# A change to a kernel

A Trainium2 kernel in raw Bass. Each change is traced through the code before it is run; then its result is given, and at the end why.

## The inputs

From the reference program:

~~~python
kernel_name = 'mk_gnn_ffn_d1_gnn_r8_3f4dca'
~~~

The reference program's inputs, by name, type and shape:

~~~text
x: float32 [6250, 256]
src: int32 [100000]
dst: int32 [100000]
L0_gnn_W: float32 [4, 256, 64]
L0_gnn_attn: float32 [4, 128]
L0_gnn_W_out: float32 [256, 256]
L0_ffn_router_w: float32 [8, 256]
L0_ffn_w1: float32 [8, 256, 256]
L0_ffn_b1: float32 [8, 256]
L0_ffn_w2: float32 [8, 256, 256]
L0_ffn_b2: float32 [8, 256]
~~~

## The kernel

This version passes the check below. Parts that the changes do not touch are left out, as marked.

~~~python
from contextlib import ExitStack
import concourse.bass as bass
from concourse import mybir
F32 = mybir.dt.float32
F32R = mybir.dt.float32r
BF16 = mybir.dt.bfloat16
I32 = mybir.dt.int32
U32 = mybir.dt.uint32
ALU = mybir.AluOpType
ACT = mybir.ActivationFunctionType
AX = mybir.AxisListType.X
ENG = mybir.EngineType
P = 128
# ... lines 14 to 16 left out
BT = 16
def gnn_ffn_kernel(nc, x, src, dst, W, attn, W_out, rw, w1, b1, w2, b2, out):
    N, D = x.shape
    E = src.shape[0]
    H, _, DH = W.shape
    NE = rw.shape[0]
    KC = D // P
    HW = DH + 1
    ROW = H * HW
    WIDE = ROW + H
    NB = N // Q
# ... lines 28 to 30 left out
    TILES = (E + (P - 1) * NB) // P
    NBAT = -(-max(TILES, (E + P * NB) // P) // BT)
    NTS = NBAT * BT
    G = -(-(NTS + 1) // P)
    GT = G * P
    QUADS = BT // 4
    RING = 3
    AB = 3
# ... lines 39 to 52 left out
    table = internal("table", (N, ROW))
# ... lines 54 to 59 left out
    with ExitStack() as ctx:
# ... lines 61 to 70 left out
        acc = sb("acc", [P, NB, ROW])
# ... lines 72 to 81 left out
        with ExitStack() as st:
            def s1(name, shape, dt=F32):
                return st.enter_context(nc.sbuf_tensor(name, shape, dt))
# ... lines 85 to 92 left out
            w1raw = s1("w1raw", [P, NE, KC, D])
            rwr = s1("rwr", [NE, D])
            CB_ = 10
            NCK = NB // CB_
            stat = s1("stat", [P, NB, 6])
            mv = s1("mv", [P, NB, 2])
            sd = s1("sd", [P, NB])
            rstd = s1("rstd", [P, NB])
            xnT = s1("xnT", [P, 2, KC, Q])
            hrow = s1("hrow", [P, 4, ROW])
            dN = s1("dN", [P, NB, H])
            dR = s1("dR", [P, NB, H])
            firstI = s1("firstI", [NCH, 1], I32)
            firstF = s1("firstF", [NCH, 1])
            diag1 = s1("diag1", [NCH, NCH])
            bval = s1("bval", [NB, 1])
            onesP = s1("onesP", [P, P])
            cmp1 = s1("cmp1", [NB, NCH])
            cnt = s1("cnt", [NB, 1])
            chF = s1("chF", [NB, 1])
            chI = s1("chI", [NB, 1], I32)
            drowI = s1("drowI", [NB, CH], I32)
            drowF = s1("drowF", [NB, CH])
            cnt2 = s1("cnt2", [NB, 1])
            offF = s1("offF", [NB, 1])
            diag2 = s1("diag2", [NB, NB])
            offR = s1("offR", [P, NB + 1])
            iota0, iota1, nR, cR, scP, pex, dev, eqR, tR, tN, wR, onesR = (
                s1(n, [P, NB]) for n in ("iota0", "iota1", "nR", "cR", "scP", "pex", "dev", "eqR", "tR", "tN", "wR", "onesR"))
            nI = s1("nI", [P, NB], I32)
            mx, r0, r0b, pr0 = (s1(n, [P, 1]) for n in ("mx", "r0", "r0b", "pr0"))
            rotF = s1("rotF", [P, GROUPS * 4])
            iotaG = s1("iotaG", [P, GROUPS * 4])
            rotB = s1("rotB", [P, GROUPS * 4])
            tauC = s1("tauC", [P, G])
# ... lines 128 to 134 stand in the diff
            winF = s1("winF", [P, G, P + 2])
            srcW = s1("srcW", [P, G, P], I32)
            srcF = s1("srcF", [P, G, P])
            rel = s1("rel", [P, G, P])
            relb = s1("relb", [P, G, P], BF16)
            flg = s1("flg", [P, G, P + 1])
            cont, single, contn = (s1(n, [P, G]) for n in ("cont", "single", "contn"))
            vals = s1("vals", [P, G, 9])
            rows = s1("rows", [9, GT])
            rowsI = s1("rowsI", [9, GT], I32)
            padI = s1("padI", [1, 3, P + 2], I32)
            (pads, setup, ident_ok, first_ld, pad_cp, ld_w, ld_r, ld_ffn, ld_w1, dv, d1, m1, ch_ok, drow_ld, d2, m2, e0_ok, dwin_ld,
             swin_ld, st_ok, sd_in, sd_out, rs_ok, xn_ok, w_ok, tr, trc, pr, prc, dN_ok, relT, relTc, srcT, srcTc, valT, valTc, rwT,
             idx_st, sel_ok) = (sem(n) for n in (
                "pads setup ident_ok first_ld pad_cp ld_w ld_r ld_ffn ld_w1 dv d1 m1 ch_ok drow_ld d2 m2 e0_ok dwin_ld "
                "swin_ld st_ok sd_in sd_out rs_ok xn_ok w_ok tr trc pr prc dN_ok relT relTc srcT srcTc valT valTc rwT "
                "idx_st sel_ok").split())
            ld_x = [sem(f"ld_x{c}") for c in range(NCK)]
            row_st = [sem(f"row_st{u}") for u in range(2)]
            xv = x.rearrange("(b p) d -> p b d", p=Q)
            tv = table.rearrange("(b p) w -> p b w", p=Q)
            SPLIT = 112
            def load_x(eng, c):
                b0 = c * CB_
                eng.dma_start(xall[0:SPLIT, b0:b0 + CB_, :], xv[0:SPLIT, b0:b0 + CB_, :]).then_inc(ld_x[c], 16)
                eng.dma_start(xall[SPLIT:Q, b0:b0 + CB_, :], xv[SPLIT:Q, b0:b0 + CB_, :]).then_inc(ld_x[c], 16)
            RELAT, SRCAT, VALAT = 36, 39, 42
            with nc.Block() as block:
                @block.sync
                def _(sp):
                    with nc.allow_non_contiguous_dma(reason="first edge of each chunk"):
                        sp.dma_start(firstI[:, :], dst.rearrange("(c e) -> c e", e=CH)[:, 0:1]).then_inc(first_ld, 16)
                    load_x(sp, 0)
                    load_x(sp, 2)
                    sp.dma_start(dstP[1:E + 1, :].rearrange("(a b) o -> a (b o)", a=16), dst.rearrange("(a b) -> a b", a=16)).then_inc(pad_cp, 16)
# ... lines 170 to 202 left out
                def _(pool):
# ... lines 204 to 214 left out
                    gp.iota(tauC[:], pattern=[[P, G]], base=0, channel_multiplier=1, **imp).then_inc(setup, 1)
                    gp.iota(tau1[:], pattern=[[P, G]], base=1, channel_multiplier=1, **imp).then_inc(setup, 1)
                    gp.iota(tauE[:], pattern=[[P * P, G]], base=-E, channel_multiplier=P, **imp).then_inc(setup, 1)
# ... lines 218 to 220 left out
                    gp.memset(offR[:, NB:NB + 1], float(E)).then_inc(setup, 1)
# ... lines 222 to 226 left out
                    pool.indirect_dma_start(out=drowI[:, :], out_offset=None, in_=dst.rearrange("(c e) -> c e", e=CH),
                                            in_offset=bass.IndirectOffsetOnAxis(ap=chI[:, 0:1], axis=0)).then_inc(drow_ld, 16)
# ... lines 229 to 237 left out
                    for g in range(G):
                        pool.indirect_dma_start(out=win[:, g, :], out_offset=None, in_=dstP[:, :],
                                                in_offset=bass.IndirectOffsetOnAxis(ap=e0I[:, g:g + 1], axis=0)).then_inc(dwin_ld, 16)
                    normal(2)
                    for g in range(G):
                        pool.indirect_dma_start(out=srcW[:, g, :], out_offset=None, in_=srcP[:, :],
                                                in_offset=bass.IndirectOffsetOnAxis(ap=e0I[:, g:g + 1], axis=0)).then_inc(swin_ld, 16)
                    normal(3)
                    normal(4)
                    pool.wait_ge(swin_ld, 16 * G)
                @block.vector
                def _(dve):
                    v = nc.vector
                    n_dv = [0]
                    def link(ins):
                        n_dv[0] += 1
                        ins.then_inc(dv, 1)
                        dve.wait_ge(dv, n_dv[0])
# ... lines 256 to 274 left out
                    for s in range(2):
                        link(v.tensor_tensor(wprod[:, :, :, :], wraw[:, :, :, :],
                                             attb[:, :, s * DH:(s + 1) * DH].unsqueeze(1).to_broadcast([P, KC, H, DH]), ALU.mult))
                        o = wcat[:, :, 0:ROW].rearrange("p c (h w) -> p c h w", h=H)[:, :, :, DH] if s == 0 else wcat[:, :, ROW:WIDE]
                        link(v.tensor_reduce(o, wprod[:, :, :, :], AX, ALU.add))
                    for k in range(KC):
                        link(v.tensor_copy(wcat[:, k, 0:ROW].rearrange("p (h w) -> p h w", h=H)[:, :, 0:DH], wraw[:, k]))
# ... lines 282 to 312 left out
                    link(v.scalar_tensor_tensor(offF[:, :], chF[:, :], float(CH), cnt2[:, :], ALU.mult, ALU.add))
# ... lines 314 to 317 left out
                    link(v.tensor_scalar(nI[:, :], nR[:, :], float(P - 1), None, ALU.add))
# ... lines 319 to 322 left out
                    total = scP[:, NB - 1:NB]
                    link(v.tensor_tensor(pex[:, :], scP[:, :], cR[:, :], ALU.subtract))
                    link(v.tensor_scalar(eqR[:, :], iota1[:, :], total, None, ALU.mult))
                    link(v.scalar_tensor_tensor(dev[:, :], scP[:, :], float(NB), eqR[:, :], ALU.mult, ALU.subtract))
                    link(v.tensor_reduce(mx[:, :], dev[:, :], AX, ALU.max))
                    link(v.scalar_tensor_tensor(eqR[:, :], dev[:, :], mx[:, 0:1], iota1[:, :], ALU.is_equal, ALU.mult))
                    link(v.tensor_reduce(r0[:, :], eqR[:, :], AX, ALU.max))
                    link(v.tensor_scalar(r0b[:, :], r0[:, :], float(NB), -float(NB), ALU.is_ge, ALU.mult))
                    link(v.tensor_tensor(r0[:, :], r0[:, :], r0b[:, :], ALU.add))
                    link(v.scalar_tensor_tensor(eqR[:, :], iota0[:, :], r0[:, 0:1], pex[:, :], ALU.is_equal, ALU.mult))
                    link(v.tensor_reduce(pr0[:, :], eqR[:, :], AX, ALU.add))
                    link(v.tensor_scalar(eqR[:, :], iota0[:, :], r0[:, 0:1], total, ALU.is_lt, ALU.mult))
                    link(v.scalar_tensor_tensor(tR[:, :], pex[:, :], pr0[:, 0:1], eqR[:, :], ALU.subtract, ALU.add))
                    link(v.tensor_tensor(tN[:, :], tR[:, :], cR[:, :], ALU.add))
                    link(v.scalar_tensor_tensor(wR[:, :], tR[:, :], -float(P), offR[:, 0:NB], ALU.mult, ALU.add))
                    tB = lambda a: a[:, :].unsqueeze(1).to_broadcast([P, G, NB])
                    cB = lambda a: a[:, :].unsqueeze(2).to_broadcast([P, G, NB])
                    link(v.tensor_tensor(le1[:, :, :], tB(tR), cB(tauC), ALU.is_le))
                    link(v.tensor_reduce(nle[:, :], le1[:, :, :], AX, ALU.add))
                    link(v.tensor_tensor(le2[:, :, :], tB(tN), cB(tauC), ALU.is_le))
                    link(v.tensor_tensor(le1[:, :, :], le1[:, :, :], le2[:, :, :], ALU.subtract))
                    link(v.tensor_reduce(inn[:, :], le1[:, :, :], AX, ALU.add))
                    link(v.tensor_tensor(le1[:, :, :], le1[:, :, :], tB(wR), ALU.mult))
                    link(v.tensor_reduce(ew[:, :], le1[:, :, :], AX, ALU.add))
                    link(v.tensor_tensor(e0[:, :], inn[:, :], tauE[:, :], ALU.mult))
                    link(v.tensor_tensor(e0[:, :], e0[:, :], ew[:, :], ALU.add))
                    link(v.tensor_scalar(e0[:, :], e0[:, :], float(E), float(E), ALU.add, ALU.min))
                    link(v.tensor_copy(e0I[:, :], e0[:, :]))
                    dve.sem_inc(e0_ok, 1)
                    stats(2)
                    norm(2)
                    link(v.tensor_tensor(le2[:, :, :], tB(tN), cB(tau1), ALU.is_equal))
                    link(v.tensor_reduce(lastT[:, :], le2[:, :, :], AX, ALU.add))
                    link(v.tensor_tensor(le2[:, :, :], tB(tR), cB(tauC), ALU.is_equal))
                    link(v.tensor_reduce(firstT[:, :], le2[:, :, :], AX, ALU.add))
                    link(v.tensor_scalar(jj[:, :], nle[:, :], -1.0, None, ALU.add))
# ... lines 359 to 366 stand in the diff
                        link(v.tensor_copy(blkb[:, :], jI[:, :]))
                        link(v.scalar_tensor_tensor(blkb[:, :], blkb[:, :], -3.0, bmod[:, :], ALU.mult, ALU.add))
                        link(v.tensor_scalar(vals[:, :, col], blkb[:, :], 512.0, None, ALU.mult))
                    link(v.tensor_scalar(vals[:, :, 6], blk[:, :], float(3 * H), None, ALU.mult))
                    link(v.scalar_tensor_tensor(blkb[:, :], jj[:, :], -float(NB), firstT[:, :], ALU.add, ALU.mult))
                    link(v.tensor_scalar(blkb[:, :], blkb[:, :], float(NB - 1), float(ROW), ALU.add, ALU.mult))
                    link(v.tensor_scalar(vals[:, :, 7], blkb[:, :], 0.0, None, ALU.max))
                    link(v.tensor_scalar(rotF[:, :], iotaG[:, :], r0[:, 0:1], None, ALU.add))
                    link(v.tensor_scalar(rotB[:, :], rotF[:, :], float(NB), -float(NB), ALU.is_ge, ALU.mult))
                    link(v.tensor_tensor(rotF[:, :], rotF[:, :], rotB[:, :], ALU.add))
                    link(v.tensor_scalar(rotF[:, :], rotF[:, :], float(NB - 1), float(Q), ALU.min, ALU.mult))
                    link(v.tensor_copy(rotI[:, :, :].rearrange("p g k -> p (g k)"), rotF[0:1, :]))
                    stats(3)
                    norm(3)
                    dve.wait_ge(dwin_ld, 16 * G)
                    link(v.tensor_copy(winF[:, :, :], win[:, :, :]))
                    link(v.tensor_scalar(blkb[:, :], blk[:, :], float(Q), None, ALU.mult))
                    link(v.tensor_tensor(rel[:, :, :], winF[:, :, 1:P + 1], blkb[:, :].unsqueeze(2).to_broadcast([P, G, P]), ALU.subtract))
                    link(v.tensor_scalar(rel[:, :, :], rel[:, :, :], 200.0, None, ALU.min))
                    link(v.tensor_copy(relb[:, :, :], rel[:, :, :]))
                    link(v.tensor_tensor(flg[:, :, 1:P], winF[:, :, 2:P + 1], winF[:, :, 1:P], ALU.not_equal))
                    link(v.memset(flg[:, :, 0:P + 1:P], 0.0))
                    link(v.tensor_scalar(flg[:, :, :], flg[:, :, :], -BIG, None, ALU.mult))
                    dve.sem_inc(st_ok, 1)
                    link(v.tensor_tensor(cont[:, :], winF[:, :, 0], winF[:, :, 1], ALU.is_equal))
                    link(v.tensor_tensor(single[:, :], winF[:, :, 1], winF[:, :, P], ALU.is_equal))
                    link(v.tensor_tensor(contn[:, :], winF[:, :, P], winF[:, :, P + 1], ALU.is_equal))
                    link(v.tensor_tensor(contn[:, :], contn[:, :], lastT[:, :], ALU.is_gt))
                    link(v.tensor_tensor(contn[:, :], contn[:, :], single[:, :], ALU.mult))
                    link(v.tensor_tensor(single[:, :], single[:, :], cont[:, :], ALU.mult))
                    for k, a in enumerate((cont, single, contn)):
                        link(v.tensor_scalar(vals[:, :, k], a[:, :], BIG, -BIG, ALU.mult, ALU.add))
                    link(v.tensor_copy(vals[:, :, 3], rel[:, :, 0]))
                    dve.wait_ge(swin_ld, 16 * G)
                    link(v.tensor_copy(srcF[:, :, :], srcW[:, :, :]))
                    dve.sem_inc(st_ok, 1)
# ... lines 403 to 433 left out
                def _(pe):
# ... lines 435 to 454 left out
                    def turns(a, n, done):
                        for g in range(G):
# ... lines 457 to 481 left out
                def _(act):
                    A = nc.scalar
# ... lines 484 to 490 left out
                    def root(c):
                        b0, b1_ = c * CB_, (c + 1) * CB_
                        act.wait_ge(sd_in, (c + 1) * CB_)
                        A.activation(sd[0:Q, b0:b1_], mv[0:Q, b0:b1_, 1], ACT.Sqrt, bias=eps_sb[0:Q, 0:1]).then_inc(sd_out, 1)
                    def copy_t(b):
# ... lines 496 to 498 left out
                        A.copy(xnT[:, b % 2].rearrange("p k n -> p (k n)"), bank[b % 2][:, 0:KC * Q]).then_inc(trc, 1)
                    def copy_h(b):
# ... lines 501 to 504 left out
                        A.copy(hrow[0:Q, b % 4, :], bank[2 + b % 3][0:Q, 0:ROW]).then_inc(prc, 1)
                        A.copy(dN[0:Q, b, :], bank[2 + b % 3][0:Q, ROW:WIDE]).then_inc(dN_ok, 1)
# ... lines 507 to 514 left out
        with ExitStack() as st:
# ... lines 516 to 519 left out
            agg_ps = st.enter_context(nc.psum_tensor("agg_ps", [P, AB, 512], F32))
            aggf = agg_ps[:, :, :].rearrange("p b c -> p (b c)")
# ... lines 522 to 532 left out
            ring = s2("ring", [P, RING * BT, ROW])
# ... lines 534 to 538 left out
            tabs = s2("tabs", [1, 3, 5, BT], I32)
# ... lines 540 to 577 left out
            S = {n: sem(n) for n in (
                "lk init am zr otc D e eT x1m X CC CBp rho rT arg sc al oh msg rs agg ev "
# ... lines 580 to 584 left out
            WHY = "worked out on the chip from a block number that is at most NB - 1"
            def loads(eng, ap, top_):
                return nc.values_load_multi_w_load_instructions(ap, engines=[eng], min_val=0, max_val=top_,
                                                                skip_runtime_bounds_check_because=WHY)[1]
# ... lines 589 to 598 left out
            with nc.Block() as block:
                @block.sync
                def _(sp):
                    def fetch(b):
# ... lines 603 to 608 left out
                        if b >= 3:
                            sp.wait_ge(S["agg"], BT * (b - 2))
                            sp.wait_ge(S["ev"], BT * (b - 2) - 1)
# ... lines 612 to 616 left out
                        sp.dma_start(tabs[0:1, b % 3], tab_d[:, t0:t0 + BT].unsqueeze(0)).then_inc(fld[r], 16)
                    def load_x(g):
# ... lines 619 to 621 left out
                        rows_ = loads(ENG.SP, rotI[0:1, g, :], (NB - 1) * Q)
                        for i in range(size(g)):
                            sp.dma_start(y[0:Q, u, i, :], x[bass.ds(rows_[i], Q), :]).then_inc(x_ld[u], 16)
                    def store_y(g):
                        u = g % 2
                        sp.wait_ge(S["ya"], YC(g, NE - 1, size(g) - 1))
                        rows_ = loads(ENG.SP, rotI[0:1, g, :], (NB - 1) * Q)
                        for i in range(size(g)):
                            sp.dma_start(out[bass.ds(rows_[i], Q), :], y[0:Q, u, i, :]).then_inc(y_st[u], 16)
                    fetch(0)
                    for it in range(-1, LAST):
                        if it + 2 < NBAT:
# ... lines 634 to 644 left out
                def _(pool):
                    for b in range(NBAT):
                        for k in range(BT):
                            if b >= RING and k % 4 == 0:
                                pool.wait_ge(S["agg"], BT * (b - RING) + k + 4)
                            t = b * BT + k
                            pool.indirect_dma_start(out=ring[:, b % RING * BT + k, :], out_offset=None, in_=table[:, :],
                                                    in_offset=bass.IndirectOffsetOnAxis(ap=srcE[:, t:t + 1], axis=0)).then_inc(gathered[b % RING], 16)
                @block.vector
                def _(dve):
                    v = nc.vector
                    n_lk = [0]
                    def link(ins):
                        n_lk[0] += 1
                        ins.then_inc(S["lk"], 1)
                        dve.wait_ge(S["lk"], n_lk[0])
# ... lines 661 to 668 left out
                    def onehot(b, q):
                        free = BT * b + 4 * q - 4 * OHQ + 4
                        if free > 0:
                            dve.wait_ge(S["agg"], free)
# ... lines 673 to 676 left out
                        k0 = b % RING * BT
                        dve.wait_ge(S["D"], b + 1)
                        link(v.tensor_reduce(dsum[:, :], D_ps.rearrange("p (c s) -> p c s", s=3), AX, ALU.add))
                        dve.wait_ge(gathered[b % RING], 16 * BT * (b // RING + 1))
                        zv = dsum[:, :].rearrange("p (k h) -> p k h", h=H)
                        link(v.tensor_tensor(zv, ring4[:, k0:k0 + BT, :, DH], zv, ALU.add))
                        v.scalar_tensor_tensor(eC[:, :], dsum[:, :], 0.2, dsum[:, :], ALU.mult, ALU.max).then_inc(S["e"], 1)
                    def inside(b):
                        kf, kr = flags[:, b % 2, 0:P], flags[:, b % 2, 1:P + 1]
                        dve.wait_ge(S["eT"], b + 1)
                        pair_(v.tensor_tensor_scan(FR[:, 0:P], kf, eT_ps, -BIG, ALU.add, ALU.max),
                              v.tensor_tensor_scan(FR[:, 2 * P - 1:P - 1:-1], kr[:, ::-1], eT_ps[:, ::-1], -BIG, ALU.add, ALU.max))
                        v.tensor_tensor(Xm[:, :, :], FR[:, P - 1:P + 1].unsqueeze(2).to_broadcast([ZW, 2, BT]), kmask[:, :, :],
                                        ALU.mult).then_inc(S["x1m"], 1)
                    def across(b):
                        m, cur = masks[:, b % 2], EX[:, b % 2]
                        a, ga, gb = m[:, 0, :], m[:, 1, :], m[:, 2, :]
                        dve.wait_ge(S["X"], b + 1)
                        pair_(v.tensor_tensor_scan(cur[:, 0, 1:BT + 1], ga[:, 0:BT], X_ps[:, 0, :], cur[:, 0, 0:1], ALU.add, ALU.max),
                              v.tensor_tensor_scan(cur[:, 1, BT - 1::-1], gb[:, BT - 1::-1], X_ps[:, 1, ::-1], -BIG, ALU.add, ALU.max))
                        link(v.scalar_tensor_tensor(tt_[:, :], cur[:, 0, 0:1], cur[:, 1, 0:1], a[:, 0:1], ALU.subtract, ALU.subtract))
                        pair_(v.tensor_tensor(CC[:, 0, :], cur[:, 0, 0:BT], a[:, 0:BT], ALU.add),
                              v.tensor_tensor(CC[:, 1, :], cur[:, 1, 1:BT + 1], a[:, 1:BT + 1], ALU.add))
                        pair_(v.tensor_copy(EX[:, (b + 1) % 2, 0, 0:1], cur[:, 0, BT:BT + 1]),
                              v.tensor_scalar(DG[:, :], ident[0:H, 0:H], tt_[:, 0:1], 0.0, ALU.mult, ALU.min))
                        v.tensor_scalar(ohF[:, :], iotaR[0:H, :], m[:, 3, 0:1], None, ALU.is_equal).then_inc(S["CC"], 1)
                    def whole(b):
                        kf, kr = flags[:, b % 2, 0:P], flags[:, b % 2, 1:P + 1]
                        dve.wait_ge(S["CBp"], b + 1)
                        pair_(v.tensor_tensor(Xm[:, :, :], C_ps, kmask[:, :, :], ALU.mult),
                              v.tensor_copy(scA[:, :], sc_ps))
                        link(v.tensor_reduce(CB[:, :], Xm[:, :, :], AX, ALU.add))
                        pair_(v.tensor_tensor_scan(f2[:, :], kf, eT_ps, CB[:, 0:1], ALU.add, ALU.max),
                              v.tensor_tensor_scan(r2[:, ::-1], kr[:, ::-1], eT_ps[:, ::-1], CB[:, 1:2], ALU.add, ALU.max))
                        v.tensor_tensor(rho[:, :], f2[:, :], r2[:, :], ALU.max).then_inc(S["rho"], 1)
# ... lines 712 to 723 stand in the diff
                        if q == 0:
                            dve.wait_ge(S["al"], 2 * (b + 1))
                        m = ring4[:, k0:k0 + 4, :, 0:DH]
                        al = alpha_ps[:, 4 * H * q:4 * H * (q + 1)].rearrange("p (k h) -> p k h", h=H).unsqueeze(3)
                        v.tensor_tensor(m, m, al.to_broadcast([P, 4, H, DH]), ALU.mult).then_inc(S["msg"], 1)
                    def edges(it, k):
                        b = it + 1
                        if k == 2 and 0 <= it < NBAT:
                            if b < NBAT:
                                dve.wait_ge(S["D"], b + 1)
                            onehot(it, 3)
                        if b >= NBAT:
                            return
                        if k in (4, 8, 15):
                            onehot(b, {4: 0, 8: 1, 15: 2}[k])
                        if k == 15 and b >= 1:
                            rescale(b)
                        if k == 2:
                            front(b)
                        elif k == 3:
                            inside(b)
                        elif k == 5:
                            across(b)
                        elif k == 7:
# ... lines 748 to 756 stand in the diff
                        n, j0 = size(g), g * GB
                        dve.wait_ge(S["ev"], tiles_of(g))
                        link(v.tensor_scalar(den[0:Q, 0:n, :], acc4[0:Q, j0:j0 + n, :, DH], 1e-8, None, ALU.add))
                        link(v.reciprocal(rden[0:Q, 0:n, :], den[0:Q, 0:n, :]))
                        if g > 0:
                            dve.wait_ge(S["tu"], TC(g - 1, 1))
                        v.tensor_tensor(xn[0:Q, 0:n, :].rearrange("p b (h w) -> p b h w", h=H), acc4[0:Q, j0:j0 + n, :, 0:DH],
                                        rden[0:Q, 0:n, :].unsqueeze(3).to_broadcast([Q, n, H, DH]), ALU.mult).then_inc(S["on"], 1)
                    def residual(g, part):
                        u, blocks = g % 2, parts(g)[part]
                        i0, n = blocks[0], len(blocks)
                        dve.wait_ge(x_ld[u], bytes_of(g))
                        dve.wait_ge(S["pj"], TC(g, part))
                        yb_ = y[0:Q, u, i0:i0 + n, :]
                        v.tensor_tensor(yb_, yb_, ob1[0:Q, 0:n * D].rearrange("p (b d) -> p b d", d=D), ALU.add).then_inc(S["x1"], 1)
                        dve.wait_ge(S["x1"], TC(g, part))
                        for i in blocks:
                            link(v.bn_stats(stat[0:Q, i, :], y[0:Q, u, i, :]))
                    def variance(g):
                        n = size(g)
                        m_, v_, s_ = mv[0:Q, 0:n, 0], mv[0:Q, 0:n, 1], stat[0:Q, 0:n, :]
                        pair_(v.tensor_tensor(m_, s_[:, :, 1], s_[:, :, 4], ALU.add),
                              v.tensor_tensor(v_, s_[:, :, 1], s_[:, :, 4], ALU.subtract))
                        pair_(v.tensor_scalar(m_, m_, 0.5, None, ALU.mult),
                              v.tensor_tensor(v_, v_, v_, ALU.mult))
                        pair_(v.tensor_tensor(s_[:, :, 2], s_[:, :, 2], s_[:, :, 5], ALU.add),
                              v.tensor_scalar(v_, v_, 0.25, None, ALU.mult))
                        v.scalar_tensor_tensor(v_, s_[:, :, 2], 1.0 / D, v_, ALU.mult, ALU.add).then_inc(S["va"], 1)
                    def norm(g):
                        u, n = g % 2, size(g)
                        dve.wait_ge(S["sq"], g + 1)
                        link(v.reciprocal(rstd[0:Q, 0:n], sd[0:Q, 0:n]))
                        for i in range(n):
                            v.tensor_scalar(xn[0:Q, i, :], y[0:Q, u, i, :], mv[0:Q, i, 0:1], rstd[0:Q, i:i + 1], ALU.subtract, ALU.mult).then_inc(S["xk"], 1)
                    def split_x(g, part):
# ... lines 792 to 808 left out
                    def differences(g):
                        n = size(g)
                        first = top[0:Q, 0:n, 0:1]
                        link(v.tensor_copy(topf[0:Q, 0:n, :], topi[0:Q, 0:n, 0:2]))
                        link(v.tensor_tensor(dif[0:Q, 0:n, 0:NE], lg[0:Q, 0:n, :], first.to_broadcast([Q, n, NE]), ALU.subtract))
                        v.tensor_tensor(dif[0:Q, 0:n, NE:NE + 2], top[0:Q, 0:n, 0:2], first.to_broadcast([Q, n, 2]), ALU.subtract).then_inc(S["dif"], 1)
# ... lines 815 to 910 left out
                def _(pe):
                    T = nc.tensor
                    def d_of_edges(b, half):
                        if half == 0:
# ... lines 915 to 919 left out
                                pe.wait_ge(S["oh"], QUADS * b - 1)
                        at = loads(ENG.PE, tabs[0:1, b % 3, 2, 8 * half:8 * half + 8], (NB - 1) * 3 * H)
                        for j in range(8):
                            t = 8 * half + j
                            m = T.matmul(D_ps[:, t * 3 * H:(t + 1) * 3 * H], OT[:, t * P:(t + 1) * P], d3[:, bass.ds(at[j], 3 * H)],
                                         start=True, stop=True)
                        if half == 1:
                            m.then_inc(S["D"], 1)
                    def chain(b, k):
                        if k == 3:
                            pe.wait_ge(S["e"], b + 1)
                            T.transpose(eT_ps, eC[:, :], ident[:]).then_inc(S["eT"], 1)
                        elif k == 5:
                            pe.wait_ge(S["x1m"], b + 1)
                            pe.wait_ge(S["oh"], QUADS * b + 1)
                            T.matmul(kbank[0:H, P:P + 2 * BT], sel[:, :], Xm[:, :, :].rearrange("p s k -> p (s k)"), start=True, stop=True).then_inc(S["X"], 1)
                        elif k == 7:
                            pe.wait_ge(S["CC"], b + 1)
                            T.matmul(kbank[0:ZW, P + 32:P + 64], selT[:, :], CC[:, :, :].rearrange("p s k -> p (s k)"), start=True, stop=True)
                            T.matmul(sc_ps, ohF[:, :], DG[:, :], start=True, stop=True).then_inc(S["CBp"], 1)
                        elif k == 9:
                            pe.wait_ge(S["rho"], b + 1)
                            pe.wait_ge(S["oh"], QUADS * b + 2)
                            T.transpose(rT_ps, rho[:, :], ident[0:ZW, 0:ZW]).then_inc(S["rT"], 1)
                    half = {}
                    def bank_of_tiles(b, h):
                        if h == 0:
                            pe.wait_ge(fld[b % RING], fetched(b))
                        half["at"] = loads(ENG.PE, tabs[0:1, b % 3, 0, 8 * h:8 * h + 8], (AB - 1) * 512)
                    def aggregate(b, k):
                        t, q = b * BT + k, k // 4
                        if k % 4 == 0:
                            pe.wait_ge(S["msg"], QUADS * b + q + 1)
                            pe.wait_ge(S["oh"], QUADS * b + q + 1)
                        if k == 0 and b > 0:
# ... lines 955 to 962 stand in the diff
                        if k in (0, 1) and it + 1 < NBAT:
                            d_of_edges(it + 1, k)
                        if k % 8 == 7:
                            b, h = (it, 1) if k == 7 else (it + 1, 0)
                            if 0 <= b < NBAT:
                                bank_of_tiles(b, h)
                    def edges(it, k):
                        if it + 1 < NBAT:
                            chain(it + 1, k)
                        if 0 <= it < NBAT:
                            aggregate(it, k)
                    def exact(out_, lhs, rhs):
                        terms = [(lo, hi2) for (_, lo), (hi2, _) in zip(lhs, rhs)]
                        terms += [(hi, lo2) for (hi, _), (_, lo2) in zip(lhs, rhs)]
                        terms += [(hi, hi2) for (hi, _), (hi2, _) in zip(lhs, rhs)]
                        for j, (a, b_) in enumerate(terms):
                            t = T.matmul(out_, a, b_, start=j == 0, stop=j == len(terms) - 1)
                        return t
                    def hidden(g, e, f):
                        u, w = g % 2, size(g) * Q + size(g) * Q % 2
                        if e == 0 and f == 0:
                            pe.wait_ge(S["init"], 4)
                            pe.wait_ge(S["ul"], TC(g, len(parts(g)) - 1))
                        if HC(g, e, f) > 2:
                            pe.wait_ge(S["gl"], HC(g, e, f) - 2)
                        fs = slice(f * P, (f + 1) * P)
                        exact(hbank[f][:, 0:w], [(w1h[:, e, k, fs], w1l[:, e, k, fs]) for k in range(KC)],
                              [(xTh[:, u, k, 0:w], xTl[:, u, k, 0:w]) for k in range(KC)]).then_inc(S["h1"], 1)
                    def output(g, e, i):
                        last = size(g) - 1
                        if i == 0:
                            pe.wait_ge(S["gl"], HC(g, e, 1))
                            if e > 0:
                                pe.wait_ge(S["ya"], YC(g, e - 1, 2 if last == 2 else 0))
                            elif g > 0:
# ... lines 998 to 1088 left out
                            if e == 0:
                                weights(g)
                            elif e == 1 and three:
                                bias(g, 1)
                        elif j == 3:
                            output(g, e, 1)
                        elif j == 4 and three:
                            output(g, e, 2)
                        elif j == 5 and e == 0:
                            bias(g, 0)
                    for it in range(-1, LAST):
                        p, s0 = place(it)
                        for k in range(BT):
                            edges(it, k)
                            s = s0 + k
                            if p is not None and 0 <= p < GROUPS:
                                experts(p, s)
                            if p is not None and p + 1 < GROUPS:
                                if s // 6 == NE - 1 and s % 6 in (0, 2):
                                    hidden(p + 1, 0, s % 6 // 2)
                                prepare(p + 1, s)
                            ahead(it, k)
                @block.scalar
                def _(act):
                    A = nc.scalar
                    accf = acc[:, :, :].rearrange("p b c -> p (b c)")
                    half = {}
                    def evacuate(b, k):
                        t, h = b * BT + k, k // 8
                        if k == 0:
                            act.wait_ge(fld[b % RING], fetched(b))
                        if k % 8 == 0:
                            part = slice(8 * h, 8 * h + 8)
                            half["zero"] = loads(ENG.Activation, tabs[0:1, b % 3, 1, part], (AB - 1) * 512)
                            half["from"] = loads(ENG.Activation, tabs[0:1, b % 3, 4, part], (AB - 1) * 512)
                            half["to"] = loads(ENG.Activation, tabs[0:1, b % 3, 3, part], (NB - 1) * ROW)
# ... lines 1125 to 1137 stand in the diff
                        A.copy(acc[:, NB - 1, :], agg_ps[:, (NB - 1) % AB, 0:ROW]).then_inc(S["ev"], 1)
                    def weigh(b):
                        k0 = b % RING * BT
                        act.wait_ge(S["arg"], b + 1)
                        if b > 0:
                            act.wait_ge(S["msg"], QUADS * b)
                            act.wait_ge(S["rs"], b - 1)
                        A.activation(alpha_ps, arg[:, :], ACT.Exp).then_inc(S["al"], 1)
                        A.activation(ring4[:, k0:k0 + BT, :, DH], arg[:, :].rearrange("p (k h) -> p k h", h=H), ACT.Exp).then_inc(S["al"], 1)
                        A.activation(sc[:, :], scA[:, :], ACT.Exp).then_inc(S["sc"], 1)
                    def gelu(g, e, f):
                        w = size(g) * Q
                        act.wait_ge(S["h1"], HC(g, e, f))
                        if 8 * g + e >= 2:
                            g2, e2 = (g, e - 2) if e >= 2 else (g - 1, e + NE - 2)
                            act.wait_ge(S["y2"], YC(g2, e2, size(g2) - 1))
                        A.activation(hT[:, e % 2, f, 0:w], hbank[f][:, 0:w], ACT.Gelu, bias=b1_sb[:, e, f:f + 1]).then_inc(S["gl"], 1)
                    def prepare(g, s):
                        u, n = g % 2, size(g)
                        if s == 11 or (s == 17 and n == 3):
                            part = 0 if s == 11 else 1
                            blocks = parts(g)[part]
                            act.wait_ge(S["tt"], TC(g, part))
                            if part == 1:
                                act.wait_ge(S["pj"], TC(g, 0))
                            elif g > 0:
                                act.wait_ge(S["yb"], TC(g - 1, len(parts(g - 1)) - 1))
                            A.copy(oT[:, 0:len(blocks)].rearrange("p b k c -> p (b k c)"), ob1[:, 0:len(blocks) * KC * Q]).then_inc(S["oc"], 1)
                        elif s == 25:
                            act.wait_ge(S["va"], g + 1)
                            if g > 0:
                                act.wait_ge(S["xk"], NC_(g - 1))
                            A.activation(sd[0:Q, 0:n], mv[0:Q, 0:n, 1], ACT.Sqrt, bias=eps_sb[0:Q, 0:1]).then_inc(S["sq"], 1)
                        elif s == 29 or (s == 31 and n == 3):
                            part = 0 if s == 29 else 1
                            blocks = parts(g)[part]
                            c0, m = blocks[0] * Q, len(blocks)
                            act.wait_ge(S["tu"], TC(g, part))
                            if g >= 2:
                                act.wait_ge(S["h1"], 2 * NE * (g - 1))
                                act.wait_ge(S["rt"], g - 1)
                            A.copy(xTh[:, u, :, c0:c0 + m * Q].rearrange("p k (b c) -> p b k c", c=Q),
                                   ob1[:, 0:m * KC * Q].rearrange("p (b k c) -> p b k c", k=KC, c=Q)).then_inc(S["uh"], 1)
                        elif s == 42:
                            act.wait_ge(S["dif"], g + 1)
                            A.activation(ex[0:Q, 0:n, :], dif[0:Q, 0:n, :], ACT.Exp).then_inc(S["exr"], 1)
                    def weights(g):
                        act.wait_ge(S["ct"], g + 1)
                        act.wait_ge(S["pj"], TC(g, len(parts(g)) - 1))
                        A.copy(cT[:, 0:size(g) * Q], ob1[0:NE, 0:size(g) * Q]).then_inc(S["cc"], 1)
                    for it in range(-1, LAST):
                        p, s0 = place(it)
                        for k in range(BT):
                            if 0 <= it < NBAT:
                                evacuate(it, k)
                            elif it == NBAT and k == 0:
                                evacuate_last()
                            if k == 10 and it + 1 < NBAT:
                                weigh(it + 1)
                            if p is None:
                                continue
                            s = s0 + k
                            if p + 1 < GROUPS:
# ... lines 1201 to 1207 stand in the diff
                                elif e == NE and p + 1 < GROUPS:
                                    gelu(p + 1, 0, f)
_INS = ['x', 'src', 'dst', 'L0_gnn_W', 'L0_gnn_attn', 'L0_gnn_W_out', 'L0_ffn_router_w', 'L0_ffn_w1', 'L0_ffn_b1', 'L0_ffn_w2', 'L0_ffn_b2']
_OUTS = [((6250, 256), 'float32')]
def kernel(**inputs):
    import numpy as _np
    import concourse.bacc as _bacc
    from concourse import mybir as _mybir
    from concourse.bass_utils import run_bass_kernel_spmd as _run
    nc = _bacc.Bacc("TRN2", target_bir_lowering=False, num_devices=1)
    arrays, args = {}, []
    for name in _INS:
        a = _np.ascontiguousarray(inputs[name])
        arrays[f"in_{name}_dram"] = a
        args.append(nc.dram_tensor(f"in_{name}_dram", a.shape, _mybir.dt.from_np(a.dtype), kind="ExternalInput").ap())
    for i, (shape, dtype) in enumerate(_OUTS):
        dt = _mybir.dt.from_np(_np.dtype(dtype))
        args.append(nc.dram_tensor(f"out_{i}_dram", shape, dt, kind="ExternalOutput").ap())
    gnn_ffn_kernel(nc, *args)
    r = _run(nc, [arrays], core_ids=[0])
    got = tuple(r.results[0][f"out_{i}_dram"] for i in range(len(_OUTS)))
    return got[0]
~~~

## The check

Each version is built for the chip and then run in the instruction-level simulator with its race detector on. The run must end, and the outputs must be finite and agree with the reference within bounds. A version can fail by a data race, a semaphore race, a deadlock, NaN or inf, wrong values, a read of memory that it has not written, or a refusal by the build. The simulator fills memory that was never written with NaN and refuses most reads of bytes that still belong to an earlier tile.

## Change 1, to the kernel above

~~~diff
--- before.py
+++ after.py
@@ -128,7 +128,7 @@
             tauE = s1("tauE", [P, G])
             tau1 = s1("tau1", [P, G])
             le1, le2 = (s1(n, [P, G, NB]) for n in ("le1", "le2"))
-            nle, inn, ew, lastT, firstT, e0, jj, bmod, blk, blkb = (s1(n, [P, G]) for n in ("nle", "inn", "ew", "lastT", "firstT", "e0", "jj", "bmod", "blk", "blkb"))
+            nle, inn, ew, lastT, firstT, e0, jj, jnext, bmod, blk, blkb = (s1(n, [P, G]) for n in ("nle", "inn", "ew", "lastT", "firstT", "e0", "jj", "jnext", "bmod", "blk", "blkb"))
             e0I = s1("e0I", [P, G], I32)
             jI = s1("jI", [P, G], I32)
             win = s1("win", [P, G, P + 2], I32)
@@ -359,8 +359,10 @@
                     link(v.tensor_scalar(blk[:, :], jj[:, :], r0[:, 0:1], None, ALU.add))
                     link(v.tensor_scalar(blkb[:, :], blk[:, :], float(NB), -float(NB), ALU.is_ge, ALU.mult))
                     link(v.tensor_tensor(blk[:, :], blk[:, :], blkb[:, :], ALU.add))
-                    for col, more in ((4, 0.0), (5, 1.0), (8, 2.0)):
-                        link(v.tensor_scalar(bmod[:, :], jj[:, :], more, None, ALU.add))
+                    link(v.tensor_tensor(jnext[:, :], jj[:, :], lastT[:, :], ALU.add))
+                    link(v.tensor_scalar(jnext[:, :], jnext[:, :], float(NB - 1), None, ALU.min))
+                    for col, a, more in ((4, jj, 0.0), (5, jnext, 1.0), (8, jj, 2.0)):
+                        link(v.tensor_scalar(bmod[:, :], a[:, :], more, None, ALU.add))
                         link(v.tensor_scalar(blkb[:, :], bmod[:, :], 171.0, None, ALU.mult))
                         link(v.tensor_copy(jI[:, :], blkb[:, :]))
                         link(v.tensor_scalar(jI[:, :], jI[:, :], 9, None, ALU.arith_shift_right))
@@ -712,12 +714,14 @@
                     def argument(b):
                         dve.wait_ge(S["rT"], b + 1)
                         v.tensor_tensor(arg[:, :], eC[:, :], rT_ps, ALU.subtract).then_inc(S["arg"], 1)
+                    first = {}
+                    def bank_of_first(b):
+                        first["at"] = loads(ENG.DVE, tabs[0:1, b % 3, 0, 0:4], (AB - 1) * 512)[0]
                     def rescale(b):
-                        pb = loads(ENG.DVE, tabs[0:1, b % 3, 0, 0:4], (AB - 1) * 512)
                         dve.wait_ge(S["sc"], b + 1)
                         dve.wait_ge(S["agg"], BT * b)
-                        dve.wait_ge(S["zr"], BT * b)
-                        a = aggf[:, bass.ds(pb[0], ROW)].rearrange("p (h w) -> p h w", h=H)
+                        dve.wait_ge(S["zr"], BT * b - 1)
+                        a = aggf[:, bass.ds(first["at"], ROW)].rearrange("p (h w) -> p h w", h=H)
                         v.tensor_tensor(a, a, sc[:, :].unsqueeze(2).to_broadcast([P, H, HW]), ALU.mult).then_inc(S["rs"], 1)
                     def message(b, q):
                         k0 = b % RING * BT + 4 * q
@@ -748,9 +752,11 @@
                             whole(b)
                         elif k == 9:
                             argument(b)
-                        elif k == 10 and b + 1 < NBAT:
+                        elif k == 10 and b >= 1:
+                            bank_of_first(b)
+                        if k == 10 and b + 1 < NBAT:
                             transposed_onehot(b + 1)
-                        elif 11 <= k <= 14:
+                        if 11 <= k <= 14:
                             message(b, k - 11)
                     acc4 = acc[:, :, :].rearrange("p b (h w) -> p b h w", h=H)
                     def divide(g):
@@ -955,8 +961,8 @@
                             pe.wait_ge(S["rs"], b)
                         if t == 0:
                             pe.wait_ge(S["am"], 1)
-                        else:
-                            pe.wait_ge(S["zr"], t)
+                        elif t > 1:
+                            pe.wait_ge(S["zr"], t - 1)
                         T.matmul(aggf[:, bass.ds(half["at"][k % 8], ROW)], oh[:, (4 * b + q) % OHQ, k % 4, :], ring[:, b % RING * BT + k, :],
                                  start=False, stop=True, skip_group_check=True).then_inc(S["agg"], 1)
                     def ahead(it, k):
@@ -1125,13 +1131,13 @@
                         if t == 0:
                             act.wait_ge(S["am"], 1)
                         else:
-                            act.wait_ge(S["zr"], t)
+                            act.wait_ge(S["agg"], t)
                             if t > 1:
                                 act.wait_ge(S["ev"], t - 1)
+                            A.copy(accf[:, bass.ds(half["to"][k % 8], ROW)], aggf[:, bass.ds(half["from"][k % 8], ROW)]).then_inc(S["ev"], 1)
+                            act.wait_ge(S["ev"], t)
+                            act.wait_ge(S["zr"], t)
                         A.copy(aggf[:, bass.ds(half["zero"][k % 8], ROW)], zc[:, 0:1].to_broadcast([P, ROW])).then_inc(S["zr"], 1)
-                        if t > 0:
-                            act.wait_ge(S["agg"], t)
-                            A.copy(accf[:, bass.ds(half["to"][k % 8], ROW)], aggf[:, bass.ds(half["from"][k % 8], ROW)]).then_inc(S["ev"], 1)
                     def evacuate_last():
                         act.wait_ge(S["agg"], NTS)
                         act.wait_ge(S["ev"], NTS - 1)
@@ -1201,7 +1207,7 @@
                                 prepare(p + 1, s)
                             if s == 1 and 0 <= p < GROUPS:
                                 weights(p)
-                            if s % 6 in (0, 2):
+                            if s % 6 in (1, 3):
                                 e, f = s // 6 + 1, s % 6 // 2
                                 if e < NE and 0 <= p < GROUPS:
                                     gelu(p, e, f)
~~~

### Trace

1. The diff in order.
 - Setup, buffers: one extra SBUF tensor `jnext`, `[P, G]` fp32.
 - Setup, tables: `jnext = min(jj + lastT, NB - 1)` feeds column 5 instead of `jj`; columns 4 and 8 keep `jj`.
 - DVE: the register load of tabs row 0 moves from `rescale` (k = 15) to `bank_of_first` (k = 10), and the `zr` wait drops from `BT*b` to `BT*b - 1`.
 - DVE `edges`: the k = 10 and 11..14 branches become separate `if`s.
 - PE `aggregate`: tile t > 1 waits `zr >= t - 1`, and tile 1 has no `zr` wait.
 - ACT `evacuate`: copy first, then zero, with waits on `agg`, `ev` and `zr`.
 - ACT main loop: gelu at s % 6 in (1, 3) instead of (0, 2).

2. Operands of `jnext`. It is written by a linked `tensor_tensor` from `jj` and `lastT`. Both are written earlier (`lastT` by the reduce of `le2`, `jj` by `nle - 1`) and not rewritten before. The clamp is linked too. All are fp32 in SBUF, the same partitions, `[P, G]`. Later `contn` only reads `lastT`. The growth is G words per partition, a few dozen bytes.

3. Values of column 5. `tau1` is tau + 1, so `lastT` is 1 where tN = tau + 1, i.e. on a block's last tile. Hence jnext is the block number j of tile t + 1. At block NB-1 the clamp holds it. With x = jnext + 1 at most NB = 50 (6250 rows, taking Q = 125 from unseen lines), 171x >> 9 is floor(x/3): the error x/1536 stays below 1/3. The offset is in {0, 512, 1024}, inside the bound `(AB - 1) * 512`. If a block had no tile, j would jump by two; column 7 would then already miss a block in the passing kernel, so every block has a tile on these inputs.

4. Which bank does each step touch? Row 0 ("at") is j_t mod 3, "zero" is now (j_{t+1} + 1) mod 3, and "from" is (j_t - 1) mod 3. The tabs rows follow vals columns 4 to 8, inferred from the uses.
 First trips, block 0 having many tiles: zero(0) is bank 1; tile 1 writes bank 0; copy(1) reads bank 2, zero(1) is bank 1. Middle trip, t last of j = 4: PE in bank 1, copy reads bank 0, zero hits (5+1)%3 = 0, which is the bank just read. Tile t+1, j = 5, writes bank 2, copy(t+1) reads bank 1, zero(t+1) is bank 0 again.

5. Is bank j_t clean before tile t writes it? PE waits `zr >= t - 1`, so zeros 0..t-2 have completed. Zero(t-2) covers bank j_{t-1} + 1. If tile t opens a block, that is exactly its bank; otherwise the bank is already live. A one-tile block works as well: the previous block's last tile zeroes two ahead.

6. Can a zero strike a live bank? ACT at t needs `agg >= t`. PE may be in tile t or t+1; tile t+2 needs `zr >= t + 1`. Zero(t) is bank j_{t+1}+1. Against tile t it is j_t+1 or j_t+2; against tile t+1 it is one ahead. Copy(t) reads j_t - 1, against j_t or j_t + 1: different. The Trainium skill makes any two engines on one bank and quadrant at the same time an error, so for these accesses, which no wait orders, bank distinctness is what is needed, and it holds.

7. Can a zero erase a sum not yet saved? When t is both first and last of j, zero(t) hits bank j-1, the one copy(t) saves. `act.wait_ge(S["ev"], t)` stands between them, and `ev` = t only after copies 1..t. The zero before it is ordered by `zr >= t`. Copies into the junk slot NB-1 are ordered by `ev >= t - 1`.

8. Tile 1 without a `zr` wait. If block 0 has one tile, tile 1 writes bank 1 with only the `am` initialisation behind it. What `am` covers is left out. However, the old copy(1) read bank 2 while zeros 0 and 1 both went to bank 1 (when block 0 has several tiles), so `am` must already initialise bank 2, and ACT's wait on it before zeroing bank 1 points to bank 1 also. PE took `am >= 1` at tile 0. Zero(0) goes to j_1 + 1, not tile 1's bank. When block 0 has several tiles, tile 1 stays in bank 0 anyway.

9. Accumulation bits. `start=False` adds where a bit is set and overwrites where clear; the Trainium skill says ScalarE writes do not change bits and that zero is safe either way. A bank is all zero before its first tile, so both readings agree.

10. `rescale` at T = 16b. Waits `agg >= T` and `zr >= T - 1`, so zero(T-2), covering j_{T-1}+1, is done: bank j_T is clean or live. ACT may be in zero(T-1), bank j_T+1; copy(T-1), bank j_T - 1 or j_T + 1; copy(T), bank j_T - 1; or zero(T), bank j_T+1 or +2. At T+1 it needs `agg >= T + 1`, and tile T waits `rs >= b`. No meeting in bank j_T.

11. The moved load. Is tabs[b%3] fetched by k = 10? The `fld` wait on DVE is in left-out lines; yet `inside(b)` at k = 3 reads flags and `across(b)` at k = 5 reads masks for the same b, so it plausibly lies before. The overwrite by fetch(b+3) waits `agg >= BT*(b+1)`, which follows `rs >= b`, which follows the load. `first["at"]` is set for every b >= 1 below NBAT, exactly where `rescale` runs. `first` inside `differences` is local to that function.

12. The branch rewrite: at k = 10, b = 0 skips the load and still calls `transposed_onehot(1)`; b = NBAT-1 loads only. Messages at 11..14 remain.

13. Ends. `evacuate_last` needs `agg >= NTS`, `ev >= NTS - 1`; copies 1..NTS-1 give that. The last zeros use bank (49+1)%3 = 2, while the last copy reads 49%3 = 1. SP's reuse of tabs waits `ev >= BT*(b-2) - 1`; ACT's loads at k = 0 and 8 precede that copy.

14. Does the new order deadlock? Zero(t) waits tile t-1; tile t+1 waits zero(t-1), which waits tile t-2. The chain descends. Previously evacuate(t) also waited `agg >= t`, so ACT waits for no later PE tile than before.

15. Gelu one step later. f = 1//2 = 0 and 3//2 = 1: right. gelu(p, e, 0) now comes at 6(e-1)+1, while the printed `hidden` for the next expert and `output(g, e, ...)` fall at 6e or later, as far as the visible schedule shows. For e = 0 of the next group: hidden at 42 and 44, gelu at 43 and 45, all within s < 48. At s = 1 `weights(p)` now precedes gelu(p, 1, 0); it waits `ct` from PE's `weights(g)` during e = 0, before PE needs that gelu at s >= 6. PE tiles of steps 2 and 3 need zeros of steps 0 and 1, already issued. At s = 25 and 31 `prepare` comes first; its `va` and `tu` producers are mostly unseen, but that gelu is not consumed before the next multiple of 6. `hT` and `hbank` stay guarded by `y2`, `h1` and `gl`.

16. Weighing. No bank meeting, lost sum or cycle was found. The riskiest new access is the zero of the just-evacuated bank j-1, closed by `act.wait_ge(S["ev"], t)` and by the PE wait `zr >= t - 1` before reuse. What stays open is the unseen extent of `am` and the unseen `fld` wait. The forecast is that the version should pass.

Verdict before the run: it passes the check (chance of passing: 85 in 100).

### Result

The version passed the check. It also gave the right result on a Trainium2 chip.

## Why change 1 passed

A near version failed with a data race:

~~~text
RaceCondition: Single-core race (core 0)
READ(agg_ps) without proper synchronization with prior op WRITE(agg_ps) which is Activation instruction #2266, but this READ is only synchronized with Activation instructions through #2265.
Prior Instruction I-51696 : ACT TensorCopy out=[dt.float32@agg_ps_set:R[Activation_tmp_51699][[1536, 128], [1, 260]]] in=[dt.float32@zc_set:[[1, 128], [0, 260]]]  update:S[e_zr]++1
Current Instruction I-51757 : ACT TensorCopy out=[dt.float32@acc_set:R[Activation_tmp_51764][[13000, 128], [1, 260]]] in=[dt.float32@agg_ps_set:R[Activation_tmp_51760][[1536, 128], [1, 260]]]  update:S[e_ev]++1
~~~

From that version to this one:

~~~diff
--- before.py
+++ after.py
@@ -361,4 +361,5 @@
                     link(v.tensor_tensor(blk[:, :], blk[:, :], blkb[:, :], ALU.add))
                     link(v.tensor_tensor(jnext[:, :], jj[:, :], lastT[:, :], ALU.add))
+                    link(v.tensor_scalar(jnext[:, :], jnext[:, :], float(NB - 1), None, ALU.min))
                     for col, a, more in ((4, jj, 0.0), (5, jnext, 1.0), (8, jj, 2.0)):
                         link(v.tensor_scalar(bmod[:, :], a[:, :], more, None, ALU.add))
~~~

The easiest place to break is the `agg_ps` read that now opens `evacuate(t)`. Before it, ACT waits `agg >= t` and, for t > 1, `ev >= t - 1`. `act.wait_ge(S["zr"], t)` comes only after this copy. Nothing therefore waits for zero(t-1), and the copy must not touch that zero's bank.

Bank numbers keep them apart. Zero(t-1) goes to (j_t + 1) mod 3 and copy(t) reads (j_t + 2) mod 3. This needs `jnext` of tile t-1 to equal j of tile t. At the last tile of block 49, `lastT` is 1 and the sum is 50, while the padding tile after it still has j = 49. The `ALU.min` line brings 50 back to 49: the zero takes bank 50 mod 3 = 2 and the next copy bank 51 mod 3 = 0.

Without that line the zero takes 51 mod 3 = 0, the bank the next copy reads. The message shows this pair: a write from `zc` that raises `e_zr`, then a read of `agg_ps` that raises `e_ev`, synchronized only through #2265 and not #2266. That it is this tile is likely; the message names no tile.

The deciding rule, that even on one engine, here Activation, a read must be synchronized with the earlier write, comes from the message.

The trace in hindsight. The forecast was right. Step 3 decided it in part: "At block NB-1 the clamp holds it" gives the identity that bank safety needs. Steps 4 to 7 compare zeros with PE tiles and with the copy of the same step, but never copy(t) with the unwaited zero(t-1), the pair of the near version. The numbers of step 4 do keep them apart: bank 0 against bank 1. Step 16 ranks another access as riskiest.

Steps 8 (`am`), 11 (`fld`) and 15 (`ct`, the `va` and `tu` producers, the `hidden` schedule) rested on left-out lines. The pass settles these doubts for the simulator, and the chip run adds a right result.

To carry over. When a rotating-bank copy is moved ahead of its wait on the previous clear, check that copy's bank against the previous clear's bank, especially where the index saturates at the last block and padding tiles follow.
